# A change to a kernel

A Trainium2 kernel in raw Bass. Each change is traced through the code before it is run; then its result is given, and at the end why.

## The inputs

The reference program's inputs, by name, type and shape:

~~~text
L0_attn_x: float32 [16, 256, 128]
L0_attn_W_q: float32 [128, 1024]
L0_attn_W_k: float32 [128, 1024]
L0_attn_W_v: float32 [128, 1024]
L0_attn_W_o: float32 [1024, 128]
L0_ffn_router_w: float32 [128, 8]
L0_ffn_router_b: float32 [8]
L0_ffn_W1: float32 [8, 128, 64]
L0_ffn_b1: float32 [8, 64]
L0_ffn_W2: float32 [8, 64, 128]
L0_ffn_b2: float32 [8, 128]
L1_attn_W_qkv: float32 [128, 384]
L1_attn_b_qkv: float32 [384]
L1_attn_W_out: float32 [128, 128]
L1_attn_b_out: float32 [128]
L1_attn_rel_emb_k: float32 [129, 8]
L1_attn_rel_emb_v: float32 [129, 8]
L1_ffn_router_w: float32 [128, 8]
L1_ffn_w0_kernel: float32 [8, 128, 688]
L1_ffn_w1_kernel: float32 [8, 128, 688]
L1_ffn_wo_kernel: float32 [8, 688, 128]
~~~

## The kernel

This version passes the check below. Parts that the changes do not touch are left out, as marked.

~~~python
import concourse.bass as bass
from concourse import mybir
from contextlib import ExitStack
F32 = mybir.dt.float32
BF16 = mybir.dt.bfloat16
U32 = mybir.dt.uint32
I32 = mybir.dt.int32
ALU = mybir.AluOpType
ACT = mybir.ActivationFunctionType
AX = mybir.AxisListType
P = 128
B, T, D = 16, 256, 128
NT = B * T // P
TPG = 4
NG = NT // TPG
# ... lines 16 to 18 left out
PAIRS = H0 // 2
# ... lines 20 to 31 left out
    def sb(self, name, shape, dt=F32):
        return self.ctx.enter_context(self.nc.sbuf_tensor(name, shape, dt))
# ... lines 34 to 43 left out
def up(n):
    return max(n, 0) if isinstance(n, int) else n
# ... lines 46 to 49 left out
def constants(nc, ident, mask, iota_e, ltri, ones_bf, group_base, one, load, loaded):
    with Pool(nc) as m:
# ... lines 52 to 54 left out
        with nc.Block() as block:
# ... lines 56 to 60 left out
            def _(pool):
                nc.gpsimd.memset(ident[:, :], 0.0).then_inc(cs, 1)
                nc.gpsimd.memset(mask[:, :], 1.0).then_inc(cs, 1)
# ... lines 64 to 67 left out
                nc.gpsimd.iota(io_g[:, :], pattern=[[CAP, NG], [0, TPG]], base=TIE * ET, channel_multiplier=0).then_inc(cs, 1)
# ... lines 69 to 72 left out
                nc.gpsimd.affine_select(out=mask[:, 0:T], in_=mask[:, 0:T], compare_op=ALU.is_ge, fill=0.0,
                                        base=0, pattern=[[1, T]], channel_multiplier=-1).then_inc(cs, 1)
                nc.gpsimd.affine_select(out=mask[:, T:T + P], in_=mask[:, T:T + P], compare_op=ALU.is_ge, fill=0.0,
# ... lines 76 to 80 left out
def norm_stage(nc, x_all, xn_all, xnT_all, ident, router, logits, tag, loaded=None, loads=0):
    with Pool(nc) as m:
# ... lines 83 to 100 left out
        with nc.Block() as block:
            @block.vector
            def _(v):
# ... lines 104 to 115 left out
                done(nc.vector.tensor_tensor(rstd[:, :], mean[:, :], mean[:, :], ALU.mult))
                done(nc.vector.tensor_scalar(rstd[:, :], rstd[:, :], 0.25, EPS, ALU.mult, ALU.add))
                done(nc.vector.tensor_tensor(mean[:, :], stats[:, :, 2], stats[:, :, 5], ALU.add))
                done(nc.vector.tensor_scalar(mean[:, :], mean[:, :], 1.0 / D, None, ALU.mult))
                nc.vector.tensor_tensor(rstd[:, :], rstd[:, :], mean[:, :], ALU.add).then_inc(var_ready, 1)
                done(nc.vector.tensor_tensor(mean2[:, :], stats[:, :, 1], stats[:, :, 4], ALU.add))
                done(nc.vector.tensor_scalar(mean2[:, :], mean2[:, :], 0.5, None, ALU.mult))
                v.wait_ge(std_ready, 1)
                done(nc.vector.reciprocal(rstd[:, :], rstd[:, :]))
                def group(half):
                    g = half * 2
                    for i in range(2):
# ... lines 128 to 130 left out
                        for j in range(TPG):
                            t = (g + i) * TPG + j
                            ins = nc.vector.tensor_scalar(xn[i][:, j, :], x_all[:, bass.ds(t, 1), :],
                                                          mean2[:, bass.ds(t, 1)], rstd[:, bass.ds(t, 1)],
                                                          ALU.subtract, ALU.mult)
# ... lines 136 to 139 left out
                rolled(v, NG // 2, group)
                v.wait_ge(lg_kept, NG)
            @block.scalar
            def _(a):
                a.wait_ge(var_ready, 1)
                nc.scalar.activation(rstd[:, :], rstd[:, :], ACT.Sqrt).then_inc(std_ready, 1)
                def group(half):
                    g = half * 2
                    for i in range(2):
                        a.wait_ge(xT_done, g + i + 1)
                        a.wait_ge(xT_kept, g)
                        nc.scalar.activation(xT[i][:, :], ps_t[i][:, :], ACT.Copy).then_inc(xT_ready, 1)
                rolled(a, NG // 2, group)
                a.wait_ge(xT_ready, NG)
            @block.tensor
            def _(pe):
# ... lines 156 to 171 left out
                rolled(pe, NG // 2, group)
            @block.gpsimd
            def _(pool):
# ... lines 175 to 183 left out
                rolled(pool, NG // 2, group)
                pool.wait_ge(xT_kept, NG)
                if xn_all is not None:
                    pool.wait_ge(xn_kept, NG)
# ... lines 188 to 191 left out
def top2_steps(nc, v, done, soft, iota_e, m, tag, exp_start, exp_done):
# ... lines 193 to 199 left out
    done(nc.vector.tensor_tensor(soft[:, :, :], soft[:, :, :], bc(mx[:, :], 2, E), ALU.mult))
    picks = []
    rest = soft
    for k in range(2):
# ... lines 204 to 209 left out
        done(nc.vector.tensor_scalar(cand[:, :, :], hot[:, :, :], -16.0, None, ALU.mult))
# ... lines 211 to 215 left out
        if k == 0:
            rest = m.sb(tag + "rest", shape)
            done(nc.vector.tensor_tensor(cand[:, :, :], soft[:, :, :], hot[:, :, :], ALU.mult))
            done(nc.vector.tensor_tensor(rest[:, :, :], soft[:, :, :], cand[:, :, :], ALU.subtract))
    return picks
def ffn0_stage(nc, x_all, xnT_all, logits, router_b, W1, b1, W2, b2, ident, iota_e, attn_load, attn_loaded, load_tables):
    with Pool(nc) as m:
# ... lines 223 to 250 left out
        y_added = m.sem("f0y_added")
        with nc.Block() as block:
# ... lines 253 to 264 left out
            def _(v):
# ... lines 266 to 274 left out
                done(nc.vector.tensor_tensor(g1[:, :], g1[:, :], den[:, :], ALU.mult))
                done(nc.vector.tensor_tensor(g2[:, :], g2[:, :], den[:, :], ALU.mult))
                done(nc.vector.tensor_tensor(hot1[:, :, :], hot1[:, :, :], bc(g1[:, :], 2, E), ALU.mult))
                done(nc.vector.tensor_tensor(hot2[:, :, :], hot2[:, :, :], bc(g2[:, :], 2, E), ALU.mult))
                nc.vector.tensor_tensor(wt[:, :, :], hot1[:, :, :], hot2[:, :, :], ALU.add).then_inc(wt_ready, 1)
                def group(g):
                    for c in range(FC0):
                        v.wait_ge(h_ready, g * FC0 + c + 1)
                        v.wait_ge(w_done, g * FC0 + c + 1)
                        nc.vector.tensor_tensor(hw[:, c, :], h[:, c, :], ps_w[c % 2][:, :], ALU.mult).then_inc(hw_ready, 1)
                    v.wait_ge(y_done, g + 1)
                    xs = x_all[:, bass.ds(g * TPG, TPG), :]
                    nc.vector.tensor_tensor(xs, xs, ps_y[:, :, :], ALU.add).then_inc(y_added, 1)
                rolled(v, NG, group)
                v.wait_ge(y_added, NG)
            @block.scalar
            def _(a):
# ... lines 292 to 295 left out
                def group(g):
                    a.wait_ge(w_done, g * FC0)
                    nc.scalar.activation(wx[:, :, :, :], bc(wt[:, bass.ds(g * TPG, TPG), :], 3, FF0 // E), ACT.Copy).then_inc(wx_ready, 1)
                    a.wait_ge(wT_done, g + 1)
                    nc.scalar.activation(wT[:, :], ps_t[0:E, :], ACT.Copy).then_inc(wT_ready, 1)
# ... lines 301 to 304 left out
                rolled(a, NG, group)
            @block.tensor
            def _(pe):
# ... lines 308 to 313 left out
                def group(g, last=False):
# ... lines 315 to 319 left out
                        if c >= 2:
                            pe.wait_ge(hw_ready, up(g * FC0 + c - 1))
                        for j in range(TPG):
                            gates = wx[:, j, c * EPC:(c + 1) * EPC, :].rearrange("p e f -> p (e f)")
                            ins = nc.tensor.transpose(ps_w[c % 2][:, j * P:(j + 1) * P], gates, ident[:, :])
                        ins.then_inc(w_done, 1)
                    if not last:
                        hidden(g + 1)
                    pe.wait_ge(wT_ready, g + 1)
                    pe.wait_ge(hw_ready, (g + 1) * FC0)
                    pe.wait_ge(y_added, g)
                    for j in range(TPG):
                        for c in range(FC0):
                            nc.tensor.matmul(ps_y[:, j, :], hw[:, c, j * P:(j + 1) * P], w2[:, c, :],
                                             start=(c == 0), stop=False)
                        ins = nc.tensor.matmul(ps_y[:, j, :], wT[:, j * P:(j + 1) * P], b2s[:, :], start=False, stop=True)
                    ins.then_inc(y_done, 1)
                hidden(0)
                rolled(pe, NG - 1, group)
                group(NG - 1, last=True)
CAP = (int(2.0 * GT / E) + 3) // 4 * 4
HID = int(8.0 * D) * 2 // 3
HID = HID + (8 - HID) % 8
HC = -(-HID // P)
SLOTS = E * NG * CAP
ET = NG * CAP
DROPPED = float(2 * SLOTS)
BELOW = 104.0
TIE = 16
def attn0_stage(nc, a, x_all, xnT_all, xn_all, w_in, w_out, loaded, mask, one, zeros, ident, router, iota_e, ltri, ones_bf,
                group_base, gates, slot_ids, send_ids, sent, tin, front, bias_q, bias_k, bias_v, rel_st, tabs, pick, fold):
    HB = T + P
    LAST = B - 1
    NSTEPS, GSTEPS = 9, 13
    slots, skew, rv_dram = a["slots"], a["skew"], a["rv_table"]
# ... lines 355 to 363 stand in the diff
        xn = [m.sb(f"n1xn{i}", [P, 2, D]) for i in range(2)]
        xT = [m.sb(f"n1xT{i}", [P, T]) for i in range(2)]
        lg = m.sb("g1lg", [P, TPG, E])
        mx = m.sb("g1mx", [P, TPG])
        cand = [m.sb(f"g1cand{k}", [P, TPG, E]) for k in range(2)]
        rest = m.sb("g1rest", [P, TPG, E])
        idx = [m.sb(f"g1idx{k}", [P, TPG]) for k in range(2)]
        hot = [m.sb(f"g1hot{k}", [P, TPG, E], BF16) for k in range(2)]
        kept = [m.sb(f"g1kept{k}", [P, TPG, E], BF16) for k in range(2)]
        place = [m.sb(f"g1place{k}", [P, TPG, E]) for k in range(2)]
        pk = [m.sb(f"g1pk{k}", [P, TPG, E]) for k in range(2)]
        pos = [m.sb(f"g1pos{k}", [P, TPG]) for k in range(2)]
        slot = [m.sb(f"g1slot{k}", [P, TPG]) for k in range(2)]
        real = [m.sb(f"g1real{k}", [P, TPG]) for k in range(2)]
        gone = [m.sb(f"g1gone{k}", [P, TPG]) for k in range(2)]
        d_all = m.sb("g1d", [P, NT, E])
        m2_all = m.sb("g1m2", [P, NT])
        flat = m.sb("g1flat", [P, 2, NT])
        esum = m.sb("g1esum", [P, NT])
        rpad = m.sb("t1rpad", [HD, 2, BAND])
        rlow = m.sb("t1rlow", [HD, 2, BAND])
        rparts = [m.sb(f"t1parts{i}", [HD, 2, BAND], BF16) for i in range(PARTS)]
        rvd = m.sb("t1rvd", [1, TAB, HD])
        pool_taker = m.sb("a0pool_taker", [P, 2 * NG])
        taker = m.sb("a0taker", [1, 1])
        ps_qk = m.ps("a0ps_qk", (P, 2, T))
        ps_v = m.ps("a0ps_v", (P, 2, P))
        ps_A = [m.ps(f"a0ps_A{i}") for i in range(2)]
        ps_M = [m.ps(f"a0ps_M{i}") for i in range(2)]
        ps_o = m.ps("a0ps_o")
        ps_g = m.ps("a0ps_g", (P, 512))
        ps_y = ps_g[:, 0:2 * D].rearrange("p (j d) -> p j d", j=2)
        ps_t = ps_g[:, 0:T]
        ps_l = ps_g[:, T:T + 2 * E].rearrange("p (j e) -> p j e", j=2)
        ps_p = [ps_g[:, T + (k + 1) * TPG * E:T + (k + 2) * TPG * E].rearrange("p (q e) -> p q e", q=TPG) for k in range(2)]
# ... lines 399 to 401 left out
        v_done, v_ready = m.sem("a0v_done"), m.sem("a0v_ready")
        A_done, A_ready = m.sem("a0A_done"), m.sem("a0A_ready")
        M_done, M_ready = m.sem("a0M_done"), m.sem("a0M_ready")
        o_done, o_ready = m.sem("a0o_done"), m.sem("a0o_ready")
        y_done, y_added = m.sem("a0y_done"), m.sem("a0y_added")
# ... lines 407 to 410 left out
        gate_step = m.sem("g1step")
# ... lines 412 to 418 left out
        def groups(eng, batch):
            def pair(G):
                for bb in range(2):
                    batch(G * 2 + bb, bb, not isinstance(G, int) or G * 2 + bb > 0, G - 1, not isinstance(G, int) or G > 0)
            pair(0)
            pair(1)
            with eng.Fori(2, NG - 1) as G:
                pair(G)
            pair(NG - 1)
        with nc.Block() as block:
            @block.sync
            def _(sp):
# ... lines 431 to 449 left out
                sp.dma_start(xnT_all[:, B * T:(B + 2) * T], xnT_all[:, 0:2 * T]).then_inc(to, 16)
# ... lines 451 to 453 left out
            def _(pool):
                def copy_x(b):
                    if b > 1:
                        pool.wait_ge(v_done, (b - 1) * PAIRS)
                    nc.gpsimd.tensor_copy(xb[b % 2][:, :], xnT_all[:, b * T:(b + 1) * T]).then_inc(xb_ready, 1)
                def scatter_group(g, k):
                    pool.wait_ge(ids_ready[k], g + 1)
                    nc.gpsimd.tensor_tensor(pool_taker[:, 2 * g + k:2 * g + k + 1], one[:, :], one[:, :], ALU.mult)
# ... lines 462 to 466 left out
                    row = TAB - 1 if n == 0 else 0
                    if n == 1:
                        pool.wait_ge(listed, 16)
                    nc.gpsimd.tensor_tensor(rvd[:, :, :], tin.rv[:, :, :], tin.rv[:, row:row + 1, :].to_broadcast([1, TAB, HD]),
                                            ALU.subtract).then_inc(pool_made, 1)
                nc.gpsimd.memset(pick[:, :], 1.0).then_inc(pool_made, 1)
                pool.wait_ge(pool_made, 3)
                nc.gpsimd.affine_select(out=pick[:, :], in_=pick[:, :], compare_op=ALU.is_ge, fill=0.0,
                                        base=-(GI - 1) * HD, pattern=[[HD, GI]], channel_multiplier=1).then_inc(pool_made, 1)
                pool.wait_ge(pool_made, 4)
                nc.gpsimd.affine_select(out=pick[:, :], in_=pick[:, :], compare_op=ALU.is_ge, fill=0.0,
                                        base=GI * HD - 1, pattern=[[-HD, GI]], channel_multiplier=-1).then_inc(pool_made, 1)
                pool.wait_ge(zeroed, 16 * CLEARS)
                for b in range(1, B):
                    if b < LAST:
                        copy_x(b + 1)
                    if b % 2 == 0 and b >= 4:
                        scatter_group(b // 2 - 2, 1)
                    if b % 2 == 1 and b >= 3:
                        scatter_group(b // 2 - 1, 0)
                pool.wait_ge(pool_made, 5)
            @block.tensor
            def _(pe):
                def project_qk(b, p):
                    for i in range(2):
                        ins = nc.tensor.matmul(ps_qk[:, i, :], w_in[:, i, p * P:(p + 1) * P], xnT_all[:, bass.ds(b * T, T)],
                                               start=True, stop=True)
                    ins.then_inc(qk_done, 1)
                def scores(b, p):
                    pe.wait_ge(qk_ready, b * PAIRS + p + 1)
                    for h in range(2):
                        r = slice(h * DK, (h + 1) * DK)
                        nc.tensor.matmul(ps_A[h][:, 0:T], qk[r, 1, 0:P], qk[r, 0, :], start=True, stop=True)
                        nc.tensor.matmul(ps_A[h][:, T:HB], qk[r, 1, P:T], qk[r, 0, P:T],
# ... lines 501 to 506 stand in the diff
                    ins.then_inc(v_done, 1)
# ... lines 508 to 526 stand in the diff
                    if not isinstance(b, int) or b > 0:
                        pe.wait_ge(lg_kept, b)
                    for j in range(2):
                        for p in range(PAIRS):
                            ins = nc.tensor.matmul(ps_y[:, j, :], oT[:, p, j * P:(j + 1) * P], w_out[:, p, :],
                                                   start=(p == 0), stop=(p == PAIRS - 1))
                    ins.then_inc(y_done, 1)
                def transposes(b, bb):
                    pe.wait_ge(xn_ready, b + 1)
                    for j in range(2):
                        ins = nc.tensor.transpose(ps_t[:, j * P:(j + 1) * P], xn[bb][:, j, :], ident[:, :])
                    ins.then_inc(xT_done, 1)
                def route(b, bb):
                    pe.wait_ge(xnT_kept, b + 1)
                    for j in range(2):
                        ins = nc.tensor.matmul(ps_l[:, j, :], xT[bb][:, j * P:(j + 1) * P], router[:, :], start=True, stop=True)
# ... lines 543 to 548 stand in the diff
                    ins = nc.tensor.matmul(ps_p[k], ltri[:, :], hot[k][:, :, :], start=True, stop=False)
                    for r in range(1, TPG):
                        ins = nc.tensor.matmul(ps_p[k][:, r:TPG, :], ones_bf[:, :], hot[k][:, 0:TPG - r, :], start=False,
                                               stop=(k == 0 and r == TPG - 1))
                    if k == 1:
                        for r in range(TPG):
                            ins = nc.tensor.matmul(ps_p[k], ones_bf[:, :], kept[0][:, r:r + 1, :].to_broadcast([P, TPG, E]), start=False,
                                                   stop=(r == TPG - 1))
                    ins.then_inc(place_done[k], 1)
# ... lines 558 to 568 stand in the diff
                        if gating and bb == 1 and p == 5:
                            positions(g, 1)
                        if behind and p == 6:
                            if gating and bb == 1:
                                pe.wait_ge(placed[1], g + 1)
# ... lines 574 to 587 stand in the diff
                positions(NG - 1, 0)
                positions(NG - 1, 1)
            @block.scalar
            def _(act):
                nc.scalar.sem_inc(o_ready, 1)
# ... lines 593 to 601 stand in the diff
                        act.wait_ge(y_done, b)
                    nc.scalar.activation(oT[:, p, :], ps_o[:, 0:T], ACT.Copy).then_inc(o_ready, 1)
                def root(b):
                    act.wait_ge(var_ready, b + 1)
                    nc.scalar.activation(var[:, :], var[:, :], ACT.Sqrt).then_inc(std_ready, 1)
                def keep_xT(b, bb):
                    act.wait_ge(xT_done, b + 1)
                    nc.scalar.activation(xT[bb][:, :], ps_t, ACT.Copy)
                    nc.scalar.activation(xnT_all[:, bass.ds(b * T, T)], ps_t, ACT.Copy).then_inc(xnT_kept, 1)
                def batch(b, bb, behind, g, gating):
                    n = b * PAIRS
# ... lines 613 to 629 stand in the diff
                act.wait_ge(gate_step, NG * GSTEPS)
                nc.scalar.activation(d_all[:, :, :], d_all[:, :, :], ACT.Exp).then_inc(exp_done, 1)
                nc.scalar.activation(m2_all[:, :], m2_all[:, :], ACT.Exp).then_inc(exp_done, 1)
            @block.vector
            def _(v):
                def mask_A(n):
# ... lines 636 to 645 stand in the diff
                    nc.vector.tensor_tensor(xs, xs, ps_y, ALU.add).then_inc(y_added, 1)
                def moments(b):
                    s = b * NSTEPS
                    v.wait_ge(y_added, b + 1)
                    nc.vector.memset(taker[:, :], 0.0)
                    for j in range(2):
                        nc.vector.bn_stats(stats[:, j:j + 1, :], x_all[:, bass.ds(b * 2 + j, 1), :]).then_inc(norm_step, 1)
                    v.wait_ge(norm_step, s + 2)
                    nc.vector.tensor_tensor(dif[:, :], stats[:, :, 1], stats[:, :, 4], ALU.subtract).then_inc(norm_step, 1)
                    nc.vector.tensor_tensor(m2[:, :], stats[:, :, 2], stats[:, :, 5], ALU.add).then_inc(norm_step, 1)
                    nc.vector.tensor_tensor(tot[:, :], stats[:, :, 1], stats[:, :, 4], ALU.add).then_inc(norm_step, 1)
                    v.wait_ge(norm_step, s + 5)
                    nc.vector.scalar_tensor_tensor(out=var[:, :], in0=dif[:, :], scalar=0.25, in1=dif[:, :],
                                                   op0=ALU.mult, op1=ALU.mult).then_inc(norm_step, 1)
                    nc.vector.tensor_scalar(mean[:, :], tot[:, :], 0.5, None, ALU.mult).then_inc(norm_step, 1)
                    nc.vector.tensor_scalar(m2[:, :], m2[:, :], 1.0 / D, EPS, ALU.mult, ALU.add).then_inc(norm_step, 1)
                    v.wait_ge(norm_step, s + 8)
                    nc.vector.tensor_tensor(var[:, :], var[:, :], m2[:, :], ALU.add).then_inc(var_ready, 1)
                def normalise(b, bb):
                    s = b * NSTEPS
                    v.wait_ge(std_ready, b + 1)
                    nc.vector.reciprocal(rstd[:, :], var[:, :]).then_inc(norm_step, 1)
                    v.wait_ge(norm_step, s + 9)
                    for j in range(2):
                        ins = nc.vector.tensor_scalar(xn[bb][:, j, :], x_all[:, bass.ds(b * 2 + j, 1), :], mean[:, j:j + 1], rstd[:, j:j + 1],
                                                      ALU.subtract, ALU.mult)
                    ins.then_inc(xn_ready, 1)
                    for j in range(2):
                        nc.vector.tensor_scalar(xn_all[:, bass.ds(b * 2 + j, 1), :], x_all[:, bass.ds(b * 2 + j, 1), :], mean[:, j:j + 1],
                                                rstd[:, j:j + 1], ALU.subtract, ALU.mult)
                def keep_logits(b, bb):
                    v.wait_ge(lg_done, b + 1)
                    nc.vector.tensor_copy(lg[:, 2 * bb:2 * bb + 2, :], ps_l).then_inc(lg_kept, 1)
                def step(g, n, ins):
                    ins.then_inc(gate_step, 1)
                    v.wait_ge(gate_step, g * GSTEPS + n)
                def first_choice(g, part):
                    d = d_all[:, bass.ds(g * TPG, TPG), :]
                    if part == 0:
                        v.wait_ge(lg_kept, g * 2 + 2)
                        step(g, 1, nc.vector.reduce_max(mx[:, :], lg[:, :, :], AX.X))
                        step(g, 2, nc.vector.tensor_tensor(d, lg[:, :, :], bc(mx[:, :], 2, E), ALU.subtract))
                        step(g, 3, nc.vector.tensor_scalar(d, d, -BELOW, None, ALU.max))
                        step(g, 4, nc.vector.tensor_scalar(cand[0][:, :, :], d, 0.0, -float(TIE), ALU.is_equal, ALU.mult))
                        step(g, 5, nc.vector.tensor_tensor(cand[0][:, :, :], cand[0][:, :, :], bc(iota_e[:, :], 1, TPG), ALU.add))
                    else:
                        step(g, 6, nc.vector.tensor_reduce(idx[0][:, :], cand[0][:, :, :], AX.X, ALU.min))
                        step(g, 7, nc.vector.tensor_tensor(hot[0][:, :, :], cand[0][:, :, :], bc(idx[0][:, :], 2, E), ALU.is_equal))
                        step(g, 8, nc.vector.scalar_tensor_tensor(out=rest[:, :, :], in0=hot[0][:, :, :], scalar=-BELOW, in1=d,
                                                                  op0=ALU.mult, op1=ALU.add))
                def second_choice(g):
                    most = m2_all[:, bass.ds(g * TPG, TPG)]
                    step(g, 9, nc.vector.reduce_max(most, rest[:, :, :], AX.X))
                    step(g, 10, nc.vector.tensor_tensor(cand[1][:, :, :], rest[:, :, :], bc(most, 2, E), ALU.is_equal))
                    step(g, 11, nc.vector.scalar_tensor_tensor(out=cand[1][:, :, :], in0=cand[1][:, :, :], scalar=-float(TIE),
                                                               in1=bc(iota_e[:, :], 1, TPG), op0=ALU.mult, op1=ALU.add))
                    step(g, 12, nc.vector.tensor_reduce(idx[1][:, :], cand[1][:, :, :], AX.X, ALU.min))
                    step(g, 13, nc.vector.tensor_tensor(hot[1][:, :, :], cand[1][:, :, :], bc(idx[1][:, :], 2, E), ALU.is_equal))
                def keep_places(g, k):
# ... lines 705 to 707 left out
                    nc.vector.scalar_tensor_tensor(out=kept[k][:, :, :], in0=place[k][:, :, :], scalar=float(CAP), in1=hot[k][:, :, :],
                                                   op0=ALU.is_lt, op1=ALU.mult).then_inc(kept_ready[k], 1)
                def sums(g, k):
                    s = g * 7
                    v.wait_ge(kept_ready[k], g + 1)
                    nc.vector.tensor_tensor(pk[k][:, :, :], place[k][:, :, :], kept[k][:, :, :], ALU.mult).then_inc(id_step[k], 1)
# ... lines 714 to 716 left out
                def make_ids(g, k):
# ... lines 718 to 720 left out
                    nc.vector.scalar_tensor_tensor(out=slot[k][:, :], in0=idx[k][:, :], scalar=float(ET), in1=pos[k][:, :],
                                                   op0=ALU.mult, op1=ALU.add).then_inc(id_step[k], 1)
                    nc.vector.tensor_scalar(gone[k][:, :], flat[:, k, t], -DROPPED, DROPPED, ALU.mult, ALU.add).then_inc(id_step[k], 1)
# ... lines 724 to 726 left out
                    nc.vector.tensor_tensor(real[k][:, :], slot[k][:, :], flat[:, k, t], ALU.mult).then_inc(id_step[k], 1)
# ... lines 728 to 733 left out
                def tables(part):
                    rk, bq, bv, edge_v, e = tin.rk, tin.bq, tin.bv, tin.edge_v, NREL - 1
                    if part == 0:
                        v.wait_ge(tin.loaded, 16 * tin.LOADS)
                        nc.vector.tensor_scalar(bias_q[:, :], bq[:, 0:1], float(HD) ** -0.5, None, ALU.mult)
                        nc.vector.tensor_copy(bias_k[:, :], bq[:, 1:2])
                        tstep(1, nc.vector.tensor_scalar(rpad[:, 0, REL - 1:BAND], rk[:, :], rk[:, e:e + 1], None, ALU.subtract))
                        tstep(2, nc.vector.tensor_scalar(rpad[:, 1, 0:NREL], rk[:, :], rk[:, 0:1], None, ALU.subtract))
                    if part == 1:
                        tstep(3, nc.vector.tensor_copy(rpad[:, 0, 0:REL - 1], rpad[:, 0, REL - 1:REL].to_broadcast([HD, REL - 1])))
                        tstep(4, nc.vector.tensor_copy(rpad[:, 1, NREL:BAND], rpad[:, 1, NREL - 1:NREL].to_broadcast([HD, REL - 1])))
                        tstep(5, nc.vector.tensor_copy(rparts[0][:, :, :], rpad[:, :, :]))
                    if part == 2:
                        tstep(6, nc.vector.tensor_tensor(rlow[:, :, :], rpad[:, :, :], rparts[0][:, :, :], ALU.subtract))
                        tstep(7, nc.vector.tensor_copy(rparts[1][:, :, :], rlow[:, :, :]))
                    if part == 3:
                        tstep(8, nc.vector.tensor_tensor(rlow[:, :, :], rlow[:, :, :], rparts[1][:, :, :], ALU.subtract))
                        nc.vector.tensor_copy(rparts[2][:, :, :], rlow[:, :, :]).then_inc(made, 1)
                    if part == 4:
                        for n in range(2):
                            nc.vector.tensor_tensor(bias_v[:, n, :, :], bv[:, :].rearrange("p (h d) -> p h d", h=H1),
                                                    bc(edge_v[:, n, :], 1, H1), ALU.add)
                        tstep(9, nc.vector.memset(fold[:, :, :], 0.0))
                    if part == 5:
                        for q in range(QUAD):
                            ins = nc.vector.tensor_reduce(fold[:, q, q * HD:(q + 1) * HD],
                                                          ident[:, :].rearrange("p (r d) -> p d r", d=HD), AX.X, ALU.add)
                        ins.then_inc(made, 1)
                def batch(b, bb, behind, g, gating):
                    for p in range(PAIRS):
                        mask_A(b * PAIRS + p)
                        if not behind:
                            tables(p)
                        older = gating and (not isinstance(b, int) or b > 3)
                        if p == 0:
                            if behind and (not isinstance(b, int) or b > 1):
                                keep_logits(b - 2, bb)
                            if bb == 0 and older:
                                make_ids(g - 1, 1)
# ... lines 773 to 784 stand in the diff
                            if bb == 1 and gating:
                                keep_places(g, 0)
                            if behind:
                                normalise(b - 1, 1 - bb)
                        if p == 5 and bb == 1 and gating:
                            sums(g, 0)
                            keep_places(g, 1)
                        if p == 6 and bb == 1 and gating:
# ... lines 793 to 799 stand in the diff
                keep_logits(LAST - 1, 0)
                make_ids(g - 1, 1)
                add_y(LAST)
                moments(LAST)
                normalise(LAST, LAST % 2)
                keep_logits(LAST, 1)
                first_choice(g, 0)
                first_choice(g, 1)
                second_choice(g)
                keep_places(g, 0)
                sums(g, 0)
                keep_places(g, 1)
                make_ids(g, 0)
                sums(g, 1)
                make_ids(g, 1)
                v.wait_ge(exp_done, 2)
                nc.vector.reduce_sum(esum[:, :], d_all[:, :, :], AX.X).then_inc(gate_end, 1)
                v.wait_ge(gate_end, 1)
                nc.vector.reciprocal(esum[:, :], esum[:, :]).then_inc(gate_end, 1)
                v.wait_ge(gate_end, 2)
                nc.vector.tensor_tensor(gates[:, 0, :], esum[:, :], flat[:, 0, :], ALU.mult).then_inc(gate_end, 1)
                nc.vector.tensor_tensor(m2_all[:, :], m2_all[:, :], esum[:, :], ALU.mult).then_inc(gate_end, 1)
                v.wait_ge(gate_end, 4)
                nc.vector.tensor_tensor(gates[:, 1, :], m2_all[:, :], flat[:, 1, :], ALU.mult)
def hrows(c):
    return min(P, HID - c * P)
ZW = 16
ZP = SLOTS // P * ZW // (2 * (P - 1))
CLEARS = D // ZW + 2 * 8 // ZP
def clear_dram(sp, zeros, slots_dram, skew, zeroed):
    for z in range(D // ZW):
        sp.dma_start(slots_dram.rearrange("(p s) d -> p s d", p=P)[:, :, z * ZW:(z + 1) * ZW],
                     zeros[:, :, :]).then_inc(zeroed, 16)
    some = zeros[:, :, :].rearrange("p a b -> p (a b)")[:, 0:ZP * 2 * (P - 1)].rearrange("p (n c) -> p n c", n=ZP)
    for p in range(0, HP, ZP):
        sp.dma_start(skew[0][:, p:p + ZP, 2 * BAND:2 * PITCH], some).then_inc(zeroed, 16)
        sp.dma_start(skew[1][:, p:p + ZP, 0:2 * (P - 1)], some).then_inc(zeroed, 16)
def ffn1_stage(nc, w0_d, w1_d, wo_d, slots_dram, eo_dram, xn_all, send_ids, sent, ident, x_all, b_out, xnT_all, front, parts, one, bias_q, bias_k):
    GH = NG // 2
    N = GH * CAP
    PAIRS1 = 2 * E // 2
    with Pool(nc) as m:
# ... lines 842 to 852 left out
        ps_o = [m.ps(f"f1ps_o{i}", (P, GH, D)) for i in range(2)]
# ... lines 854 to 864 left out
        with nc.Block() as block:
            @block.sync
            def _(sp):
                def experts(half, r):
# ... lines 869 to 877 left out
                    if half == 0 and isinstance(r, int):
# ... lines 879 to 904 left out
            def _(pe):
# ... lines 906 to 911 left out
                def step(R, i, last=False):
# ... lines 913 to 924 left out
                    if isinstance(R, int) and q == 1:
                        pe.wait_ge(front.sm["qk_ready"], 2)
                    for s in range(GH):
                        for c in range(HC):
                            n = hrows(c)
                            ins = nc.tensor.matmul(ps_o[i][:, s, :], hid[0:n, c, s * P:(s + 1) * P], wo[i][0:n, c, :],
# ... lines 931 to 936 left out
                for n in range(2):
                    multiply_qk(nc, front, ps_o[n][:, :, :].rearrange("p (w j) d -> p w (j d)", w=2), xnT_all, n)
# ... lines 939 to 943 left out
            def _(a):
                def keep_T(R, i):
                    a.wait_ge(xT_done, R * 2 + i + 1)
                    nc.scalar.activation(xT[i][:, :], ps_t[i][:, :], ACT.Copy).then_inc(xT_ready, 1)
                def step(R, i, last=False):
# ... lines 949 to 958 left out
                    nc.scalar.activation(eo[i][:, :, :], ps_o[i][:, :, :], ACT.Copy).then_inc(o_ready, 1)
                def pair(R):
                    for i in range(2):
                        step(R, i)
                        if isinstance(R, int) and i == 0:
                            keep_qk(nc, a, front, ps_o[1][:, :, :].rearrange("p (w j) d -> p w (j d)", w=2), bias_q, bias_k, 1)
                keep_qk(nc, a, front, ps_o[0][:, :, :].rearrange("p (w j) d -> p w (j d)", w=2), bias_q, bias_k, 0)
# ... lines 966 to 970 left out
            def _(v):
                def pair(R):
                    for i in range(2):
                        q = R * 2 + i
                        for u in range(HC):
# ... lines 976 to 978 left out
                            nc.vector.tensor_tensor(hid[0:n, u, :], ge[0:n, u % 2, :], ps_b[u % 2][0:n, :], ALU.mult).then_inc(hid_ready, 1)
# ... lines 980 to 1001 left out
class Attn1Front:
    def __init__(self, m):
# ... lines 1004 to 1009 left out
        names = ("loaded xb_ready qk_done qk_ready split parts_out stacked0 stacked1 v_done v_ready R_done R_ready "
                 "S_done S_ready P_ready T_done Ta_ready Tv_ready X_done X_ready c_done cT_ready rrep_ready "
                 "rdT_done rdT_ready y_done y_added pool_step vec_step cleared ids_ready rows_in first_added combined").split()
# ... lines 1013 to 1018 left out
        ins = nc.tensor.matmul(ps_p[:, w, :], front.w_in[:, w, :], xnT_all[:, bass.ds(n * T, T)], start=True, stop=True)
# ... lines 1020 to 1026 left out
def split_qk(ops, eng, front, one, n, free, count):
# ... lines 1028 to 1031 left out
    for k in range(PARTS):
        ins = ops.tensor_tensor(prt[:, k, :, :], src[:, :, :], bc(one[:, :].to_broadcast([P, T]), 1, 2), ALU.mult)
# ... lines 1034 to 1081 left out
def attn1_stage(nc, front, x_all, xnT_all, a, gates, slot_ids, ident, one, bias_q, bias_k, bias_v, rel_st, tabs, pick, fold):
    skew, parts = a["skew"], a["parts"]
    S2 = 2 * B
    LAG = 2
    RING = 4
    with Pool(nc) as m:
# ... lines 1088 to 1118 left out
        def steps(eng, step):
            for i in range(4):
                step(0, i)
            with eng.Fori(1, B // 2) as r:
# ... lines 1123 to 1132 left out
        def tiles_behind(r, i):
            return 2 if not isinstance(r, int) else i
        with nc.Block() as block:
            @block.tensor
            def _(pe):
                def project_qk(n):
                    pe.wait_ge(sm["v_ready"], up(n - 1))
# ... lines 1140 to 1170 left out
                def rel_values(s, b, it, k):
                    pe.wait_ge(sm["X_ready"], up(s * 4 + k - 1))
                    if k == 1:
                        pe.wait_ge(sm["v_ready"], b + 1)
# ... lines 1175 to 1185 left out
                def weigh(s, b, it, q):
                    if q == 0:
                        pe.wait_ge(sm["rdT_ready"], s + 1)
                        pe.wait_ge(sm["v_ready"], b + 1)
# ... lines 1190 to 1201 left out
                def reciprocals(s):
                    pe.wait_ge(sm["rrep_ready"], s + 1)
                    pe.wait_ge(sm["y_added"], s)
# ... lines 1205 to 1208 left out
                def step(r, i):
# ... lines 1210 to 1213 left out
                    behind = tiles_behind(r, i)
                    prev_b = r * 2 + par - (1 if it == 0 else 0)
                    for hp in range(HP):
# ... lines 1217 to 1222 left out
                        elif behind >= 1:
# ... lines 1224 to 1226 left out
                        if behind >= 2 and hp == 1:
                            project_out(s - 2)
                        if behind >= 1:
# ... lines 1230 to 1248 left out
                for k in range(4):
                    rel_values(last, B - 1, 1, k)
                for q in range(QUAD):
                    weigh(last, B - 1, 1, q)
# ... lines 1253 to 1255 left out
            def _(act):
                def keep_R(s, hp):
# ... lines 1258 to 1260 left out
                    nc.scalar.activation(Rt[:, hp, :, :], ps_R[:, :, :].rearrange("p n c -> p c n"), ACT.Copy).then_inc(sm["R_ready"], 1)
# ... lines 1262 to 1266 left out
                def keep_rdT(s):
                    act.wait_ge(sm["rdT_done"], s + 1)
                    act.wait_ge(sm["cT_ready"], s)
                    nc.scalar.activation(rdT[:, :], rdT_ps, ACT.Copy).then_inc(sm["rdT_ready"], 1)
                def keep_T(s, it, k):
                    act.wait_ge(sm["T_done"], s * HP + k + 1)
                    act.wait_ge(sm["c_done"], up(s - 1))
                    nc.scalar.activation(PT[it][:, :, 2 * k:2 * k + 2, :].rearrange("p j h i -> p h j i"), ps_T[k % 2][:, :, :, :],
                                         ACT.Copy).then_inc(sm["Ta_ready"], 1)
                def step(r, i):
                    s = r * 4 + i
                    it, par = tile_of(i)
                    behind = tiles_behind(r, i)
                    for hp in range(HP):
                        keep_R(s + 1, hp)
                        exponentials(s, it, hp)
                        if hp % 2 == 0:
                            if hp >= LAG:
                                keep_T(s, it, hp - LAG)
                            elif behind >= 1:
                                keep_T(s - 1, 1 - it, hp + HP - LAG)
                        if behind >= 1 and hp == 2:
# ... lines 1289 to 1297 left out
            def _(v):
                def keep_v(n):
                    v.wait_ge(sm["v_done"], n + 1)
                    v.wait_ge(sm["c_done"], n * 2)
                    for tile in range(2):
                        to = vx[:, tile, :, :, :].rearrange("p j (g q) c -> p j g q c", q=QUAD)
                        src = ps_p[:, 0, :].rearrange("p (j g q d) -> p j g q d", j=2, q=QUAD, d=HD)
                        bias = bias_v[:, tile, :, :].rearrange("p (g q) d -> p g q d", q=QUAD)
                        for q in range(QUAD):
                            ins = nc.vector.tensor_tensor(to[:, :, :, q, q * HD:(q + 1) * HD], src[:, :, :, q, :],
                                                          bc(bias[:, :, q, :], 1, 2), ALU.add)
                    ins.then_inc(sm["v_ready"], 1)
# ... lines 1310 to 1322 left out
                def pick_diagonal(s, k):
# ... lines 1324 to 1326 left out
                    nc.vector.tensor_tensor(out, ps_X[k % 2], bc(bc(pick[:, :], 1, H1), 1, 2), ALU.mult).then_inc(sm["X_ready"], 1)
                def divide(s):
# ... lines 1329 to 1331 left out
                    nc.vector.tensor_tensor(cT[:, :], ctx_ps, rdT[:, :], ALU.mult).then_inc(sm["cT_ready"], 1)
                def add_y(s):
                    v.wait_ge(sm["y_done"], s + 1)
                    xs = x_all[:, bass.ds(s, 1), :]
                    nc.vector.tensor_tensor(xs, xs, y_ps.unsqueeze(1), ALU.add).then_inc(sm["y_added"], 1)
                def combine(s):
                    v.wait_ge(sm["rows_in"], (s + 1) * 32)
                    v.wait_ge(sm["y_added"], s + 1)
                    xs = x_all[:, bass.ds(s, 1), :]
                    for k in range(2):
                        if k == 1:
                            v.wait_ge(sm["first_added"], s + 1)
                        nc.vector.scalar_tensor_tensor(out=xs, in0=rows[:, k:k + 1, :], scalar=gates[:, k, bass.ds(s, 1)], in1=xs,
                                                       op0=ALU.mult, op1=ALU.add).then_inc(sm["first_added" if k == 0 else "combined"], 1)
# ... lines 1346 to 1356 left out
                def step(r, i):
                    s = r * 4 + i
                    it, par = tile_of(i)
                    behind = tiles_behind(r, i)
                    for hp in range(HP):
                        add_scores(r, i, hp)
                        if hp == 0:
                            if behind >= 2:
                                divide(s - 2)
                            if it == 1:
                                keep_v(r * 2 + par)
                        if hp == 1 and behind >= 1:
                            invert(s - 1, 1 - it)
                        if hp % 2 == 1:
                            if hp >= LAG:
                                keep_T(s, it, hp - LAG)
                            elif behind >= 1:
                                keep_T(s - 1, 1 - it, hp + HP - LAG)
                        if hp == 1 and behind >= 2:
                            add_y(s - 2)
                        if behind >= 1 and 3 <= hp < 7:
                            pick_diagonal(s - 1, hp - 3)
                        if hp == 7 and behind >= 2:
# ... lines 1380 to 1395 left out
                v.wait_ge(sm["combined"], 2 * B)
            @block.gpsimd
            def _(pool):
# ... lines 1399 to 1401 left out
                def gather(s):
# ... lines 1403 to 1405 left out
                    nc.gpsimd.tensor_tensor(pool_taker[:, :], one[:, :], one[:, :], ALU.mult)
# ... lines 1407 to 1425 left out
            def _(sp):
# ... lines 1427 to 1466 left out
                sp.wait_ge(stacked[0], (B // 2 + 1) * STACK)
                sp.wait_ge(sm["parts_out"], (B + 2) * 16)
                for q in range(QUARTERS - 1):
                    sp.wait_ge(skew_in[q], (2 * B + 1) * 16)
                sp.wait_ge(skew_out[3], (2 * B + 1) * 16)
# ... lines 1472 to 1479 left out
def program(nc, a):
    with Pool(nc) as m:
# ... lines 1482 to 1489 left out
        xnT_all = m.sb("xnT_all", [P, (B + 2) * T])
# ... lines 1491 to 1500 left out
        with Pool(nc) as t:
# ... lines 1502 to 1508 left out
            with Pool(nc) as g:
                mask = g.sb("mask", [P, T + P])
# ... lines 1511 to 1515 left out
                w_out0 = g.sb("a0w_out", [P, PAIRS, D])
                w_loaded = g.sem("a0loaded")
                constants(nc, ident, mask, iota_e, ltri, ones_bf, group_base, one, load, x_loaded)
# ... lines 1519 to 1524 left out
                attn0_stage(nc, a, x_all, xnT_all, xn_all, w_in0, w_out0, w_loaded, mask, one, zeros, ident, router[:, 1, :], iota_e, ltri,
# ... lines 1526 to 1535 left out
def kernel(**inputs):
# ... lines 1537 to 1550 left out
    aps["out"] = nc.dram_tensor("out", (B, T, D), F32, kind="ExternalOutput").ap()
# ... lines 1552 to 1554 left out
~~~

## The check

Each version is built for the chip and then run in the instruction-level simulator with its race detector on. The run must end, and the outputs must be finite and agree with the reference within bounds. A version can fail by a data race, a semaphore race, a deadlock, NaN or inf, wrong values, a read of memory that it has not written, or a refusal by the build. The simulator fills memory that was never written with NaN and refuses most reads of bytes that still belong to an earlier tile.

## Change 1, to the kernel above

~~~diff
--- before.py
+++ after.py
@@ -355,9 +355,9 @@
     with Pool(nc) as m:
         xb = [m.sb(f"a0xb{i}", [P, T]) for i in range(2)]
         qk = m.sb("a0qk", [P, 2, T])
-        vv = m.sb("a0v", [P, 2, P])
+        vv = [m.sb(f"a0v{i}", [P, 2, P]) for i in range(2)]
         AT = [m.sb(f"a0AT{i}", [P, HB]) for i in range(2)]
-        MT = [m.sb(f"a0MT{i}", [P, HB]) for i in range(2)]
+        MT = [[m.sb(f"a0MT{i}{h}", [P, HB]) for h in range(2)] for i in range(2)]
         oT = m.sb("a0oT", [P, PAIRS, T])
         stats = m.sb("n1stats", [P, 2, 6])
         dif, m2, tot, var, mean, rstd = [m.sb("n1" + n, [P, 2]) for n in "dif m2 tot var mean rstd".split()]
@@ -501,6 +501,8 @@
                                          start=True, stop=True).then_inc(A_done, 1)
                 def values(b, p, bb):
                     pe.wait_ge(xb_ready, b + 1)
+                    if p > 0 or not isinstance(b, int) or b > 0:
+                        pe.wait_ge(v_ready, b * PAIRS + p)
                     for j in range(2):
                         ins = nc.tensor.matmul(ps_v[:, j, :], xb[bb][:, j * P:(j + 1) * P], w_in[:, 2, p * P:(p + 1) * P],
                                                start=True, stop=True)
@@ -508,19 +510,21 @@
                 def squares(b, p):
                     for h in range(2):
                         pe.wait_ge(A_ready, (b * PAIRS + p) * 2 + h + 1)
+                        if p > 0 or not isinstance(b, int) or b > 0:
+                            pe.wait_ge(M_ready, (b * PAIRS + p - 1) * 2 + h + 1)
                         nc.tensor.matmul(ps_M[h][:, 0:T], AT[h][:, 0:P], AT[h][:, 0:T], start=True, stop=True)
                         nc.tensor.matmul(ps_M[h][:, T:HB], AT[h][:, P:T], AT[h][:, P:T], start=True, stop=False)
                         nc.tensor.matmul(ps_M[h][:, T:HB], AT[h][:, T:HB], AT[h][:, T:HB],
                                          start=False, stop=True).then_inc(M_done, 1)
-                def outputs(n):
+                def outputs(n, i):
                     pe.wait_ge(o_ready, n + 1)
                     pe.wait_ge(v_ready, n + 1)
                     rows = [slice(h * DK, (h + 1) * DK) for h in range(2)]
                     for h, r in enumerate(rows):
                         pe.wait_ge(M_ready, n * 2 + h + 1)
-                        nc.tensor.matmul(ps_o[r, 0:T], vv[:, 0, r], MT[h][:, 0:T], start=True, stop=False)
+                        nc.tensor.matmul(ps_o[r, 0:T], vv[i][:, 0, r], MT[i][h][:, 0:T], start=True, stop=False)
                     for h, r in enumerate(rows):
-                        ins = nc.tensor.matmul(ps_o[r, P:T], vv[:, 1, r], MT[h][:, T:HB], start=False, stop=True)
+                        ins = nc.tensor.matmul(ps_o[r, P:T], vv[i][:, 1, r], MT[i][h][:, T:HB], start=False, stop=True)
                     ins.then_inc(o_done, 1)
                 def project_out(b):
                     pe.wait_ge(o_ready, (b + 1) * PAIRS + 1)
@@ -543,6 +547,7 @@
                     ins.then_inc(lg_done, 1)
                 def positions(g, k):
                     if k == 0:
+                        pe.wait_ge(y_added, B if isinstance(g, int) and g == NG - 1 else 2 * g + 3)
                         pe.wait_ge(gate_step, g * GSTEPS + GSTEPS)
                     else:
                         pe.wait_ge(kept_ready[0], g + 1)
@@ -558,11 +563,13 @@
                 def batch(b, bb, behind, g, gating):
                     for p in range(PAIRS):
                         scores(b, p)
+                        if behind or p > 1:
+                            outputs(b * PAIRS + p - 2, p % 2)
                         if p < PAIRS - 1:
                             project_qk(b, p + 1)
                         elif not isinstance(b, int) or b < LAST:
                             project_qk(b + 1, 0)
-                        if behind and p == 1:
+                        if behind and p == 2:
                             project_out(b - 1)
                         if gating and bb == 1 and p == 3:
                             positions(g, 0)
@@ -574,14 +581,13 @@
                             transposes(b - 1, 1 - bb)
                         if behind and p == 7:
                             route(b - 1, 1 - bb)
-                        if behind or p > 0:
-                            outputs(b * PAIRS + p - 1)
                         values(b, p, bb)
                         squares(b, p)
                 pe.wait_ge(loaded, 16 * 4)
                 project_qk(0, 0)
                 groups(pe, batch)
-                outputs(B * PAIRS - 1)
+                outputs(B * PAIRS - 2, 0)
+                outputs(B * PAIRS - 1, 1)
                 project_out(LAST)
                 transposes(LAST, LAST % 2)
                 route(LAST, LAST % 2)
@@ -593,9 +599,9 @@
                 def keep_qk(n):
                     act.wait_ge(qk_done, n + 1)
                     nc.scalar.activation(qk[:, :, :], ps_qk[:, :, :], ACT.Copy).then_inc(qk_ready, 1)
-                def keep_v(n):
+                def keep_v(n, i):
                     act.wait_ge(v_done, n + 1)
-                    nc.scalar.activation(vv[:, :, :], ps_v[:, :, :], ACT.Copy).then_inc(v_ready, 1)
+                    nc.scalar.activation(vv[i][:, :, :], ps_v[:, :, :], ACT.Copy).then_inc(v_ready, 1)
                 def keep_o(n, p, b):
                     act.wait_ge(o_done, n + 1)
                     if p == 0 and (not isinstance(b, int) or b > 0):
@@ -613,17 +619,18 @@
                     for p in range(PAIRS):
                         if behind and p == 4:
                             root(b - 1)
+                        if p > 1:
+                            keep_o(n + p - 2, p - 2, b)
+                        elif behind:
+                            keep_o(n + p - 2, PAIRS + p - 2, b - 1)
                         if p < PAIRS - 1 or not isinstance(b, int) or b < LAST:
                             keep_qk(n + p + 1)
                         if behind and p == 6:
                             keep_xT(b - 1, 1 - bb)
-                        if p > 0:
-                            keep_o(n + p - 1, p - 1, b)
-                        elif behind:
-                            keep_o(n - 1, PAIRS - 1, b - 1)
-                        keep_v(n + p)
+                        keep_v(n + p, p % 2)
                 keep_qk(0)
                 groups(act, batch)
+                keep_o(B * PAIRS - 2, PAIRS - 2, LAST)
                 keep_o(B * PAIRS - 1, PAIRS - 1, LAST)
                 root(LAST)
                 keep_xT(LAST, LAST % 2)
@@ -636,10 +643,10 @@
                     for h in range(2):
                         v.wait_ge(A_done, n * 2 + h + 1)
                         nc.vector.tensor_tensor(AT[h][:, :], ps_A[h][:, 0:HB], mask[:, :], ALU.mult).then_inc(A_ready, 1)
-                def mask_M(n):
+                def mask_M(n, i):
                     for h in range(2):
                         v.wait_ge(M_done, n * 2 + h + 1)
-                        nc.vector.tensor_tensor(MT[h][:, :], ps_M[h][:, 0:HB], mask[:, :], ALU.mult).then_inc(M_ready, 1)
+                        nc.vector.tensor_tensor(MT[i][h][:, :], ps_M[h][:, 0:HB], mask[:, :], ALU.mult).then_inc(M_ready, 1)
                 def add_y(b):
                     v.wait_ge(y_done, b + 1)
                     xs = x_all[:, bass.ds(b * 2, 2), :]
@@ -773,12 +780,13 @@
                             if bb == 1 and gating:
                                 first_choice(g, 0)
                         if p == 1:
+                            if bb == 1 and gating:
+                                first_choice(g, 1)
+                        if p == 2:
+                            if bb == 1 and gating:
+                                second_choice(g)
                             if behind:
                                 add_y(b - 1)
-                            if bb == 1 and gating:
-                                first_choice(g, 1)
-                        if p == 2 and bb == 1 and gating:
-                            second_choice(g)
                         if p == 3 and behind:
                             moments(b - 1)
                         if p == 4:
@@ -793,7 +801,7 @@
                             make_ids(g, 0)
                         if p == 7 and bb == 1 and gating:
                             sums(g, 1)
-                        mask_M(b * PAIRS + p)
+                        mask_M(b * PAIRS + p, p % 2)
                 nc.vector.memset(zeros[:, :, :], 0.0).then_inc(zero_ready, 1)
                 groups(v, batch)
                 g = NG - 1
~~~

### Trace

1. Hunks in order.
   - Buffers: `vv` becomes two [P,2,P] tiles; `MT` becomes `MT[i][h]`, four [P,HB] tiles.
   - `values`: new wait on `v_ready`. `squares`: new wait on `M_ready`.
   - `outputs(n, i)`: reads `vv[i]`, `MT[i][h]`.
   - `positions`, k=0: new wait on `y_added`.
   - PE `batch`: `outputs` moves up after `scores` and lags by two; `project_out` moves from p=1 to p=2; the tail gets two `outputs`.
   - ACT: `keep_v(n, i)`; `keep_o` lags by two and moves ahead of `keep_qk`; the tail gets two `keep_o`.
   - DVE: `mask_M(n, i)`; `add_y` moves to p=2, after `second_choice`.

2. Constants. NT = 16*256/128 = 32, NG = 8, B = 16, PAIRS = 8 (p reaches 7), so n = 8b+p runs 0..127. HB = 384. The growth per partition is 1024 + 2*1536 = 4096 bytes. The full total cannot be formed from the printed lines. Printed large tiles such as `xnT_all` (18 KiB) and `oT` (8 KiB) are each small against about 208 KiB usable. The names `a0v0`, `a0v1`, `a0MT00`..`a0MT11` collide with no printed name.

3. Are the slots consistent? `mask_M(b*PAIRS+p, p%2)` and `keep_v(n+p, p%2)` write slot p%2. `outputs(b*PAIRS+p-2, p%2)` reads n-2; PAIRS is even, so the parity matches. At b=1, p=0, `outputs(6, 0)` reads what p=6 wrote in slot 0. The tail gives 126→0 and 127→1. At b=0 `behind` is false and `p > 1` starts with n=0. Every slot read was written under the same index.

4. Is anything read before it is ready in `outputs(m)`? It waits `v_ready` ≥ m+1 (after `keep_v(m)`) and `M_ready` ≥ 2m+h+1. The second loop reads both halves after both waits. For m=0 this means `v_ready` ≥ 1 and `M_ready` ≥ 1, then 2. The values match the increments.

5. Can slot n%2 be overwritten while `outputs(n-2)` reads it? `mask_M(n)` waits `M_done` ≥ 2n+h+1, incremented by a matmul of `squares(n)`. In step n the PE issues `outputs(n-2)` earlier, and the Trainium skill's TensorE page states that matmuls start and complete in program order. Likewise `keep_v(n)` waits `v_done` ≥ n+1 from `values(n)`, also after `outputs(n-2)`.

6. PSUM `ps_v` and `ps_M`. Before the change, `outputs(n-1)` ahead of `values` carried `v_ready` ≥ n and `M_ready` up to 2n; those waits left with it. Now `values(n)` waits `v_ready` ≥ 8b+p = n, so `keep_v(n-1)` has read the bank. `squares(n)` waits `M_ready` ≥ 2(n-1)+h+1 per bank. For n=8: 8, then 15 and 16. Only n=0 skips, where no reader exists. Both banks are covered.

7. PSUM `ps_A`, `ps_qk`, and `AT`. `scores(n)` overwrites `ps_A` after `squares(n-1)` waited `A_ready` ≥ 2(n-1)+2. `AT` is rewritten after `A_done` of `scores(n)`, issued after `squares(n-1)`. `project_qk(n+1)` follows the `qk_ready` ≥ n+1 wait of `scores(n)`. These need nothing from the moved block.

8. PSUM `ps_o`. `o_ready` starts at 1 by `sem_inc`, so after `keep_o(m)` it is m+2. `outputs(m)` waits m+1, which is `keep_o(m-1)`. Overwriting is ordered.

9. `oT`. `project_out(b-1)` at p=2 waits `o_ready` ≥ 8b+1, i.e. `keep_o(8b-1)`, which ACT issues at p=1 of batch b. The next writer of `oT[:,0]` is `keep_o(8b, 0, b)` at ACT p=2, and it waits `y_done` ≥ b, set by `project_out(b-1)`. At p=0,1 the slots are 6 and 7 with `b-1`, which belong to the old batch, before `project_out` reads them. Could PE p=2 and ACT p=2 block each other? `outputs(8b)` needs `o_ready` 8b+1, already given at p=1; `project_out` needs that value and `lg_kept` ≥ b-1, given by `keep_logits(b-2)` at DVE p=0. ACT is then released, with `keep_qk` behind it needed only by PE p=3. No cycle.

10. The shared bank `ps_g` holds `ps_y`, `ps_t`, `ps_l` and `ps_p`. Does a PE write meet `add_y`? Formerly `add_y` preceded `second_choice`, so `gate_step` covered it. Now `add_y` follows, and `gate_step` 13 no longer implies it. The new wait is 2g+3. In pair G, bb=1, g = G-1 and b = 2G+1; `project_out(2G)` has `add_y` making `y_added` 2G+1 = 2g+3. First trip: G=1, g=0, value 3. Loop: G=4, g=3, value 9. Last pair: g=6, value 15. Tail: g=7 gives B=16, reached by `add_y(LAST)`; 17 would never come, and the condition avoids it. In bb=0 batches the next `ps_g` write is `transposes`, whose `xn_ready` wait follows `add_y`.

11. Other `ps_g` order: `project_out` waits `lg_kept`; `transposes` comes after `placed[1]` where gating; `route` waits `xnT_kept`. `project_out` one step later meets none of the p=3, 5, 6, 7 writers out of order, since all are PE instructions with these waits. Part of the DVE code at p=4 is left out, but its printed lines keep their places.

12. Does the norm chain stall? DVE p=2: `second_choice` depends on its own engine only, then `add_y(b-1)` waits `y_done` b; PE needs no DVE p=2 result after `mask_A` to reach `project_out`, because `outputs(8b)` uses `M_ready` of p=0. DVE p=3: `moments`. ACT p=4: `root` waits `var_ready`. DVE p=4: `normalise` waits `std_ready`. PE p=4 scores need `keep_qk` from ACT p=3. PE p=6 `transposes` comes after `project_qk`; ACT p=6 takes `keep_o(n-2)`, `keep_qk`, `keep_xT`, in the order PE produces them. PE p=3 `positions` waits on `add_y`, ahead of `mask_M(8b+2)` on DVE, whose `squares` is already issued. No cycle.

13. ACT against PE in one step: `outputs(n-2)`, `project_qk(n+1)`, `values(n)` against `keep_o(n-2)`, `keep_qk(n+1)`, `keep_v(n)`. Same order. Tail: `outputs(127)` needs `o_ready` 128 from `keep_o(126)`; `project_out(15)` needs 129 from `keep_o(127)`, and `lg_kept` 15 from `keep_logits(LAST-1)`. All counts are reached.

14. Weighing. Arithmetic and matmul groups are unchanged and operands stay in SBUF or in the same PSUM banks. The riskiest new access is `positions(g, 0)` writing the bank that `add_y` reads, closed by `pe.wait_ge(y_added, B if ... else 2 * g + 3)`. Next is `squares` on `ps_M`, closed by its `M_ready` wait. No fault was found; the version is expected to pass, with the unseen space total as the small remainder.

Verdict before the run: it passes the check (chance of passing: 93 in 100).

### Result

The version passed the check. It also gave the right result on a Trainium2 chip.

## Why change 1 passed

A near version failed with a data race:

~~~text
PsumBankConflict: PSUM bank conflict (core 0): PE WRITE(a0ps_g) and the earlier DVE READ(a0ps_g) both use PSUM bank 7, partitions 0-31, and nothing orders them: the earlier instruction is DVE instruction #323 and engine PE is only synchronized with DVE instructions through #322.
Prior Instruction I-4367 : DVE TensorTensor wait:S[a0y_done]>=3 out=[dt.float32@x_all_set+512:[[4096, 128], [1, 256]]] in=[dt.float32@x_all_set+512:[[4096, 128], [1, 256]], dt.float32@a0ps_g_set:[[512, 128], [1, 256]]] op=AluOpType.add  update:S[a0y_added]++1
[cut]
~~~

From that version to this one:

~~~diff
--- before.py
+++ after.py
@@ -548,4 +548,5 @@
                 def positions(g, k):
                     if k == 0:
+                        pe.wait_ge(y_added, B if isinstance(g, int) and g == NG - 1 else 2 * g + 3)
                         pe.wait_ge(gate_step, g * GSTEPS + GSTEPS)
                     else:
~~~

The easiest place to break was bank `ps_g`, which holds both `ps_y` and the `ps_p` tiles. Before the change, DVE ran `add_y(b - 1)` at p == 1, ahead of `first_choice(g, 1)` and `second_choice(g)`. DVE is strict FIFO, so the wait `gate_step` ≥ `g * GSTEPS + GSTEPS` in `positions` also covered the read of `ps_y`. The change puts `add_y` after `second_choice`, so the thirteenth step can be counted while `add_y` has yet to read the bank. The added line `pe.wait_ge(y_added, B if ... else 2 * g + 3)` restores the order.

The near version lacks only that line. Its message names a DVE add waiting `S[a0y_done]>=3` at `x_all_set+512`, which is `add_y(2)`, instruction #323. PE is synchronized through #322, likely the `hot[1]` step that brings `gate_step` to 13. The PE write is likely `positions(0, 0)`, where the added wait asks for 3, the value that `add_y(2)` produces.

The columns are disjoint, yet the message reports a conflict by bank and partitions. The Trainium skill's PSUM page likewise has collisions per bank and quadrant, whatever the columns. The near version on a chip: not run.

The waits that left with the moved `outputs` are replaced by `v_ready` in `values` and `M_ready` in `squares`.

The trace in hindsight. The forecast was right. Step 10 decided it: it named `add_y` slipping behind `second_choice`, and its values 3, 9, 15 and 16 recount correctly, with 17 out of reach because `y_added` ends at 16. Steps 5 and 6 rightly closed the slots and the banks `ps_v` and `ps_M`. The result settles the space doubt of step 2, whose total could not be formed, and the freedom from deadlock argued in steps 12 and 13. Step 11 leaned in part on DVE code that is left out.

To carry over. When a reader of a PSUM bank is moved later on its engine, recheck every wait of another engine that covered it only through a later instruction's semaphore, including waits guarding writes to other columns of the same bank.
